# A change to a kernel

A Trainium2 kernel in raw Bass. Each change is traced through the code before it is run; then its result is given, and at the end why.

## The inputs

From the reference program:

~~~python
kernel_name = 'mk_decoder_postln_d1_seqx_r4_4de6a4'
~~~

The reference program's inputs, by name, type and shape:

~~~text
x: float32 [4, 512, 512]
itok_BxS_13_99985: int32 [4, 512]
ctx_2048: float32 [4, 512, 512]
L0_attn_Wq: float32 [512, 512]
L0_attn_Wk: float32 [512, 512]
L0_attn_Wv: float32 [512, 512]
L0_attn_Wo: float32 [512, 512]
L0_attn_Wg1: float32 [512, 32]
L0_attn_Wg2: float32 [32, 512]
L0_attn_norm_weight: float32 [512]
L0_ffn_gate_weight: float32 [128, 512]
L0_ffn_gate_up_proj: float32 [48, 384, 512]
L0_ffn_down_proj: float32 [48, 512, 192]
L0_ffn_old_to_new: int32 [128]
~~~

## The kernel

This version passes the check below. Parts that the changes do not touch are left out, as marked.

~~~python
from contextlib import ExitStack
import numpy as np
import concourse.bass as bass
from concourse import mybir
F32 = mybir.dt.float32
F32R = mybir.dt.float32r
BF16 = mybir.dt.bfloat16
F16 = mybir.dt.float16
I32 = mybir.dt.int32
U32 = mybir.dt.uint32
ALU = mybir.AluOpType
ACT = mybir.ActivationFunctionType
AX = mybir.AxisListType
P = 128
D = 512
KC = D // P
NB, SEQ = 4, 512
CH = SEQ // P
TOK = NB * SEQ
NT = TOK // P
H, HD = 16, 32
# ... lines 22 to 28 left out
SLOT_T = NT + E1 - 1
SLOTS = SLOT_T * P
W_PARTS = 7
OLD, E2, TOPK = 128, 48, 8
HALF_D = D // 2
FI = 192
CAP = 192
HALF = CAP // 2
NA, NBB = 12, 16
GE = 8
# ... lines 39 to 41 left out
NG = E2 // GE
ROW = D + E2
PIECES = [(j, j + 2) for j in range(0, NT - 2, 2)] + [(NT - 2, NT - 1), (NT - 1, NT)]
# ... lines 45 to 50 stand in the diff
TAKEN = -3e38
ATTN_PACK = [("eye", P, (P,)), ("cos", P, (CH, HD)), ("sin", P, (CH, HD)), ("dk", P, (H,)), ("lam", P, (G,)), ("nw", P, (KC,)),
             ("dq", P, (G, P)), ("block", P, (P,)), ("wg1", P, (KC, RANK)), ("heads", P, (HD,))]
SORT_PACK = [("before", P, (P,)), ("ids", P, (NT,)), ("tile_no", P, (SLOT_T,)), ("n_iota", P, (E2,)),
             ("ab_iota", P, (NA + NBB,)), ("place_no", HALF, (2 * GE,)), ("diag8", GE * NA, (GE,)),
             ("row_ids", P, (NT,)), ("spread", GE * NA, (HALF,)), ("own_b", HALF, (NBB // 2,)), ("rows", P, (P,))]
def pack_rows(arrays, parts):
    out = np.zeros((P, sum(int(np.prod(shape)) for _, _, shape in parts)), np.float32)
    at = 0
    for name, rows, shape in parts:
        n = int(np.prod(shape))
        out[0:rows, at:at + n] = arrays.pop(name).reshape(rows, n)
        at += n
# ... lines 64 to 100 left out
def build(nc, d):
    with ExitStack() as ctx:
        def sb(name, shape, dt=F32):
            return ctx.enter_context(nc.sbuf_tensor(name, shape, dt))
        def sem(name):
            return ctx.enter_context(nc.semaphore(name))
        def sem2(name):
            return [sem(name + "_even"), sem(name + "_odd")]
        def unpack(name, parts):
            pack = sb(name, [P, sum(int(np.prod(shape)) for _, _, shape in parts)])
            packs[name] = pack
            views, at = [], 0
# ... lines 113 to 121 left out
        def whole(t):
            return t[(slice(None),) * len(t.shape)]
        arena = sb("arena", [P, ARENA])
        cut = [0]
        def take(name, shape, dt=F32):
            words = int(np.prod(shape[1:])) * mybir.dt.size(dt) // 4
            at, cut[0] = cut[0], cut[0] + (words + 7) // 8 * 8
            assert cut[0] <= ARENA, (name, cut[0])
            part = arena[0:shape[0], at:at + words]
            if dt != F32:
                part = part.bitcast(dt)
            axes = "abcd"[:len(shape) - 1]
            if len(axes) == 1:
                return part
            return part.rearrange(f"p ({' '.join(axes)}) -> p {' '.join(axes)}", **dict(zip(axes[1:], shape[2:])))
# ... lines 137 to 140 left out
        token_of_slot_d = nc.dram_tensor("token_of_slot", (SLOTS, 1), I32, kind="Internal").ap()
        flags_d = nc.dram_tensor("flag_rows", (TOK + SPARE, E2), F32, kind="Internal").ap()
        eye, cos, sin, dk, lam, nw, dq, block_diag, wg1, heads = unpack("attn_pack", ATTN_PACK)
        before, ids, tile_no, n_iota, ab_iota, place_no, diag8, row_ids, spread, own_b, rows = unpack("sort_pack", SORT_PACK)
# ... lines 145 to 150 left out
        zero = sb("zero", [P, D])
# ... lines 152 to 204 left out
        slot_token = sb("slot_token", [P, SLOT_T], I32)
# ... lines 206 to 231 left out
        flag_rows = take("flag_rows", [P, NT, E2])
# ... lines 233 to 247 left out
        GU = KC * 2 * FI
# ... lines 249 to 259 left out
        place_token = sb("place_token", [HALF, (E2 + GE) * 2], I32)
        cut[0] = 0
        xgT = take("xgT", [P, 2, KC, CAP])
        w_col = take("w_col", [HALF, 2, 2])
        g_a = take("g_a", [P, CAP]); g_c = take("g_c", [P, CAP])
        h_a = take("h_a", [P, 2, CAP])
        h_c = take("h_c", [P, 2, CAP])
# ... lines 267 to 272 stand in the diff
        raw_flat = raw[:, :, :, :].rearrange("p e k n -> p (e k n)")
        y2_all = raw_flat.rearrange("p (j n) -> p j n", n=D)
        with ExitStack() as until_c:
            w_hi = until_c.enter_context(nc.sbuf_tensor("w_hi", [P, 4, KC, D], F32R))
            w_lo = until_c.enter_context(nc.sbuf_tensor("w_lo", [P, 4, KC, D], F32R))
        down_parts = sb("down_parts", [P, 2, 2, 2, D], F32R)
        wdn_hi = [down_parts[:, 0, k] for k in range(2)]
# ... lines 280 to 291 stand in the diff
        PT, PX, PO, PM, PS = 0, 1, 2, 3, 4
        attn_in = sem("attn_in"); late_in = sem("late_in"); sort_in = sem("sort_in"); gate_in = sem("gate_in"); ctx_in = sem("ctx_in"); weights_in = [sem("weights_in_" + str(i)) for i in range(RING)]; wo_in = sem("wo_in")
        w_high = sem("w_high"); w_split = sem("w_split"); x_high = sem("x_high"); x_split = sem("x_split")
# ... lines 295 to 301 stand in the diff
        v_copied = sem("v_copied")
        q_silu = sem("q_silu"); k_silu = sem("k_silu")
# ... lines 304 to 310 left out
        o_made = sem("o_made"); o_gated = sem("o_gated"); squared = sem("squared"); ms_made = sem("ms_made"); ms_copied = sem("ms_copied"); ms_turned = sem("ms_turned")
        ms_plus = sem("ms_plus"); rms_made = sem("rms_made"); o_normed = sem("o_normed")
# ... lines 313 to 319 stand in the diff
        x2_made = sem("x2_made")
# ... lines 321 to 327 stand in the diff
        got = [sem("got_" + str(i)) for i in range(4)]; c_turned = sem2("c_turned"); c_copied = sem("c_copied"); w_copied = sem2("w_copied")
        gu_made = sem2("gu_made"); g_made = sem("g_made"); h_made = sem("h_made")
# ... lines 330 to 336 stand in the diff
            with eng.Fori(0, NB - 1) as i:
                for c in range(2, CH):
# ... lines 339 to 343 left out
        def split_ahead(b, c):
            return not (isinstance(b, int) and b == NB - 1 and c >= 2)
# ... lines 346 to 349 left out
        def at_least(eng, s, n):
            if not (isinstance(n, int) and n <= 0):
# ... lines 352 to 386 left out
        block = ctx.enter_context(nc.Block())
        @block.sync
        def _(sp):
            sp.dma_start(xT[:, 0], d["xT"][0]).then_inc(xT_in[0], 16)
            for i, half in enumerate(HALVES):
                sp.dma_start(raw[:, 2, half], d["wqkv"][:, 2, half]).then_inc(weights_in[i], 16)
            sp.dma_start(tok_i[:, :], d["tok"]).then_inc(sort_in, 16)
            sp.dma_start(whole(packs["sort_pack"]), d["sort_pack"]).then_inc(sort_in, 16)
            for n in range(2):
                for i, half in enumerate(HALVES):
                    sp.dma_start(raw[:, n, half], d["wqkv"][:, n, half]).then_inc(weights_in[2 * (n + 1) + i], 16)
            sp.dma_start(whole(packs["attn_pack"]), d["attn_pack"]).then_inc(attn_in, 16)
# ... lines 399 to 401 left out
            sp.dma_start(whole(decay), d["decay"]).then_inc(late_in, 16)
# ... lines 403 to 405 left out
                sp.dma_start(x_res[:, c, :], d["x"][c * P:(c + 1) * P, :]).then_inc(x_in[c % 2], 16)
            sp.dma_start(gatew[:, :], d["gate_weight"]).then_inc(gate_in, 16)
# ... lines 408 to 414 stand in the diff
                    sp.dma_start(flags_d[r:r + TOK // 2, :].rearrange("(p j) n -> p (j n)", p=P), zero[:, 0:NT // 2 * E2]).then_inc(rows_cleared, 16)
                for k in range(2):
                    r = TOK + k * P
                    sp.dma_start(x1_d[r:r + P, :], zero[:, :]).then_inc(x1_kept[k], 16)
                    sp.dma_start(x2_d[r:r + P, 0:D], zero[:, :]).then_inc(rows_cleared, 16)
                    sp.dma_start(x2_d[r:r + P, D:ROW], zero[:, 0:E2]).then_inc(rows_cleared, 16)
                    sp.dma_start(y_d[r:r + P, :], zero[:, :]).then_inc(rows_cleared, 16)
                    sp.dma_start(y2_d[r:r + P, :], zero[:, :]).then_inc(rows_cleared, 16)
# ... lines 423 to 426 left out
            def a_tile(b, c, first, last):
                t = 4 * b + c
                if not first and not last:
# ... lines 430 to 432 left out
                sp.dma_start(y2_d[bass.ds(P * t, P), :], zero[:, :]).then_inc(y_cleared, 16)
                if isinstance(t, int) and t == 1:
                    spare_rows()
                    sp.wait_ge(w_split, W_PARTS)
                    sp.dma_start(whole(raw), d["ctxw"]).then_inc(ctx_in, 16)
                if not (isinstance(t, int) and t < 2):
                    store_x1(*last_of(*last_of(b, c)))
# ... lines 440 to 446 stand in the diff
                sp.dma_start(wgu[slot], d["gu"][bass.ds(n, 1)].rearrange("a p k o -> (a p) k o"), max_dma_last_dim=2048).then_inc(weights_in[slot], 16)
                sp.dma_start(wdn[slot], d["dn"][bass.ds(n, 1), 0:P, :].rearrange("a p h -> (a p) h")).then_inc(weights_in[slot], 16)
                sp.dma_start(wdn_rest[slot], d["dn"][bass.ds(n, 1), P:FI, :].rearrange("a p h -> (a p) h")).then_inc(weights_in[slot], 16)
            sp.wait_ge(x1_got[0], 32)
            sp.wait_ge(w_split, W_PARTS + E1)
            for n in range(4):
# ... lines 453 to 459 stand in the diff
            for n in range(4, RING):
                load_expert(n, n)
            with sp.Fori(0, E2 // RING - 1) as i:
                for m in range(RING):
                    sp.wait_ge(gu_made[m % 2], (RING // 2) * i + m // 2 + 1)
                    sp.wait_ge(dn_split[m % 2], (RING // 2) * i + m // 2 + 1)
                    load_expert(RING * i + m + RING, m)
            for p in range(2):
                sp.wait_ge(gu_made[p], (E2 - 4) // 2)
                sp.wait_ge(dn_split[p], (E2 - 4) // 2)
            sp.wait_ge(y_added[1], 32 * (DUAL // 2))
            for q in range(NT // 2):
                at_least(sp, y2_in[q % 2], 16 * (q // 2))
                sp.dma_start(y2_all[:, 2 * q:2 * (q + 1), :], y2_d[2 * q * P:2 * (q + 1) * P, :].rearrange("(j p) n -> p j n", p=P)).then_inc(y2_in[q % 2], 16)
            def rows_of(rows_d, q):
                lo, hi = PIECES[q]
# ... lines 476 to 482 stand in the diff
            for q in range(LAST):
                sp.wait_ge(out_made, q + 1)
                sp.dma_start(rows_of(d["out"], q), y_all[:, slice(*PIECES[q]), :]).then_inc(out_kept, 16)
            sp.wait_ge(out_kept, 16 * LAST)
        @block.tensor
        def _(pe):
# ... lines 489 to 569 left out
            def score(t):
# ... lines 571 to 573 left out
                for g in range(G):
                    for j in range(HG):
                        rows = slice(j * HD, (j + 1) * HD)
# ... lines 577 to 587 left out
            def a_tile(b, c, first, last):
# ... lines 589 to 628 left out
                if first:
                    pe.wait_ge(sort_v, 5)
# ... lines 631 to 642 left out
            pe.wait_ge(x_high, 1)
            first_project(2, 0, PX, v_made)
# ... lines 645 to 651 stand in the diff
            pe.wait_ge(attn_in, 16)
            tiles_of_a(pe, a_tile, CH - 1)
# ... lines 654 to 656 left out
            gate_low(b, c)
            turn_sums(b, c - 1)
# ... lines 659 to 665 stand in the diff
            pe.wait_ge(o_gated, t)
            pe.wait_ge(st_new, 3 * b + c)
# ... lines 668 to 683 left out
            def turn_x(p, k, place):
                pe.wait_ge(x1_got[p], 16 * (k + 1))
# ... lines 686 to 697 left out
            def turn_h(p, k, half):
                pe.wait_ge(h1_made, 2 * (2 * k + p) + half + 1)
# ... lines 700 to 732 left out
            def flags_by_token(t, group):
                pe.wait_ge(flagged, SLOT_T - BY_PE + 2 + (2 + group if t else 0))
                first, last = t == 0, t == BY_PE - 1
# ... lines 736 to 780 left out
            first, second = slice(0, GE), slice(GE, E2)
# ... lines 782 to 793 left out
            CT, CG, CY = 0, 2, 4
# ... lines 795 to 802 left out
            def c_up(p, k, slot, turn):
                pe.wait_ge(*weights_of(slot, turn))
                pe.wait_ge(c_copied, 2 * (2 * k + p + 1))
# ... lines 806 to 810 left out
                m.then_inc(gu_made[p], 1)
            def c_down(p, k):
                pe.wait_ge(dn_split[p], k + 1)
                pe.wait_ge(h_split, 2 * k + p + 1)
                at_least(pe, y_scaled[1 - p], 2 * (k + p))
                for h in range(2):
                    cols = slice(h * HALF, (h + 1) * HALF)
                    parts = [(ha_hi[:, p, cols], wdn_hi[p][:, 0, :]), (ha_hi[:, p, cols], wdn_lo[p][:, 0, :]),
                             (ha_lo[:, p, cols], wdn_hi[p][:, 0, :]), (hc[:, p, cols], wdn_hi[p][:, 1, :]),
                             (hc[:, p, cols], wdn_lo[p][:, 1, :])]
                    for i, (lhs, rhs) in enumerate(parts):
                        m = pe.matmul(ps[0:HALF, CY + h, :], lhs, rhs, start=(i == 0), stop=(i == len(parts) - 1))
                m.then_inc(dn_made[p], 1)
            def c_expert(n, p, k, left, slot, turn):
                first, last = is_first(n), left == 0
                c_up(p, k, slot, turn)
                if not last:
                    c_turn(1 - p, k + p, *next_place(slot, turn))
                if not first:
                    c_down(1 - p, k - (1 - p))
            c_turn(0, 0, 0, 0)
# ... lines 832 to 837 stand in the diff
                t = 4 * b + c
                act.wait_ge(v_made, t + 1)
                if not (isinstance(t, int) and t < 2):
                    act.wait_ge(o_made, t - 1)
                act.activation(v[:, c % 2, :], ps[:, PX, :], ACT.Copy).then_inc(v_copied, 1)
# ... lines 843 to 848 left out
            def copy_q(t):
                act.wait_ge(q_turned, t + 1)
                act.activation(whole(qT), ps[:, PT, :].rearrange("p (g t) -> p g t", g=G), ACT.Copy).then_inc(qT_copied, 1)
            def copy_g1(t):
                act.wait_ge(g1_made, t + 1)
                act.activation(g1[:, :], ps[:, PM, 0:P], ACT.Copy).then_inc(g1_copied, 1)
            def copy_sums(b, c):
# ... lines 856 to 858 left out
                act.activation(ms_rows[:, :], ps[:, PS, 0:P], ACT.Copy).then_inc(ms_copied, 1)
            def copy_k(t):
                act.wait_ge(k_turned, t + 1)
                act.activation(whole(kT), ps[:, PT, :].rearrange("p (g t) -> p g t", g=G), ACT.Copy).then_inc(kT_copied, 1)
            def gate(t):
                act.wait_ge(gate_made, t + 1)
                at_least(act, o_gated, t)
                act.activation(whole(tanh_gate), ps[:, PM, :].rearrange("p (g t) -> p g t", g=G), ACT.Tanh, scale=0.5).then_inc(gate_sig, 1)
            def high_o(t):
                act.wait_ge(o_normed, t + 1)
                at_least(act, wo_made, t)
                act.activation(whole(o_hi), whole(normed), ACT.Copy).then_inc(o_high, 1)
            def square(t):
                act.wait_ge(o_gated, t + 1)
                at_least(act, ms_made, t)
                act.activation(whole(squares), whole(gated), ACT.Square).then_inc(squared, 1)
# ... lines 875 to 895 left out
            def spread_r(b, c):
# ... lines 897 to 899 left out
                act.activation(r_wide[:, :].rearrange("p (h i) -> p h i", h=H), rms_inv[:, :].unsqueeze(2).to_broadcast([P, H, HD]),
                               ACT.Copy).then_inc(r_spread, 1)
            def high_x(b, c):
# ... lines 903 to 905 left out
                act.activation(whole(x_hi), xT[:, c % 2], ACT.Copy).then_inc(x_high, 1)
            def high_wo():
                act.wait_ge(wo_in, 16)
                act.wait_ge(attn_in, 16)
                for k in range(KC):
                    m = act.activation(w_hi[:, 3, k, :], raw[:, 3, k, :], ACT.Copy, scale=nw[:, k:k + 1])
# ... lines 912 to 918 stand in the diff
                for i, half in enumerate(HALVES):
                    act.wait_ge(weights_in[2 * at + i], 16)
                    act.activation(w_hi[:, n, half], raw[:, n, half], ACT.Copy).then_inc(w_high, 1)
# ... lines 922 to 946 left out
            def high_x1(p, k):
                act.wait_ge(xg1_turned, 2 * k + p + 1)
                at_least(act, s_made, 2 * (2 * k + p))
                act.activation(whole(x_hi).rearrange("p k t -> p (k t)"), ps[:, BT, :], ACT.Copy).then_inc(x_high, 1)
            def front(p, k):
                at_least(act, h1_made, 2 * (2 * k + p))
                for half in range(2):
                    cols = slice(half * HALF_D, (half + 1) * HALF_D)
                    act.wait_ge(s_made, 2 * (2 * k + p) + half + 1)
# ... lines 956 to 980 left out
            CT, CG, CY = 0, 2, 4
            def copy_x(p, k):
                act.wait_ge(c_turned[p], k + 1)
                act.activation(xgT[:, p, 0:2, :], ps[:, CT, 0:2 * CAP].rearrange("p (q s) -> p q s", q=2), ACT.Copy)\
                   .then_inc(c_copied, 1)
            def scale_y(p, k):
                act.wait_ge(dn_made[p], k + 1)
                act.wait_ge(w_copied[p], k + 1)
                at_least(act, y_added[p], 32 * k)
                if is_first(k):
                    act.wait_ge(y_seeded[0], 16 * (SLOT_T - SLOT_T // 2))
                    act.wait_ge(y_seeded[1], 16 * (SLOT_T // 2))
                act.activation(ye[:, p, 0, :], ps[0:HALF, CY, :], ACT.Copy, scale=w_col[:, p, 0:1]).then_inc(y_scaled[p], 1)
            def c_expert(n, p, k, left, slot, turn):
                first, last = is_first(n), left == 0
                act.wait_ge(*weights_of(slot, turn))
                at_least(act, dn_made[p], k)
                act.activation(wdn_hi[p][:, 0, :], wdn[slot], ACT.Copy)
                act.activation(wdn_hi[p][0:P // 2, 1, :], wdn_rest[slot], ACT.Copy)
                act.activation(wdn_hi[p][P // 2:P, 1, :], wdn_rest[slot], ACT.Copy).then_inc(dn_high, 1)
                act.wait_ge(gu_made[p], k + 1)
                at_least(act, h_made, 2 * (2 * k + p))
                act.activation(g_a[:, :], ps[:, CG, 0:CAP], ACT.Silu).then_inc(g_made, 1)
                act.activation(g_c[P // 2:P, :], ps[0:P // 2, CG + 1, 0:CAP], ACT.Silu).then_inc(g_made, 1)
                if not last:
                    copy_x(1 - p, k + p)
                act.wait_ge(h_made, 2 * (2 * k + p + 1))
# ... lines 1008 to 1020 stand in the diff
                    m = act.activation(y_all[:, j, :], y_all[:, j, :], ACT.Identity, bias=shift3[:, j:j + 1], scale=rstd3[:, j:j + 1])
                m.then_inc(out_made, 1)
# ... lines 1023 to 1029 stand in the diff
                dve.wait_ge(sort_v, 1)
                for e in range(E1 - 1):
                    m = dve.tensor_scalar(ge[:, e, :], tok_f[:, :], float(PER * (e + 1)), None, ALU.is_ge)
                m.then_inc(sort_v, 1)
                dve.wait_ge(sort_v, 2)
                dve.tensor_scalar(onehot[:, 0, :], ge[:, 0, :], -1.0, 1.0, ALU.mult, ALU.add)
                dve.tensor_tensor(onehot[:, 1:E1 - 1, :], ge[:, 0:E1 - 2, :], ge[:, 1:E1 - 1, :], ALU.subtract)
                dve.tensor_copy(onehot[:, E1 - 1, :], ge[:, E1 - 2, :]).then_inc(sort_v, 1)
            def place_tokens():
                dve.wait_ge(sort_p, 1)
                dve.tensor_copy(whole(total).rearrange("p e j -> p (e j)"), ps[:, PO, 64:64 + E1 * NT]).then_inc(sort_v, 1)
                dve.tensor_copy(whole(rank).rearrange("p e j -> p (e j)"), ps[:, PO, 0:E1 * NT]).then_inc(sort_v, 1)
                dve.wait_ge(sort_v, 5)
                for e in range(E1):
                    m = dve.tensor_tensor_scan(cum[:, e, :], ones[:, 0:NT], total[:, e, :], 0.0, ALU.mult, ALU.add)
                m.then_inc(sort_v, 1)
                dve.wait_ge(sort_v, 6)
                for e in range(E1):
                    m = dve.tensor_scalar(lot[:, e, :], tile_no[:, 0:NT], float(P), cum[:, e, NT - 1:NT], ALU.mult, ALU.is_lt)
                m.then_inc(sort_v, 1)
                dve.tensor_tensor(whole(rank), whole(rank), whole(cum), ALU.add).then_inc(sort_v, 1)
                dve.wait_ge(sort_v, 8)
                dve.tensor_reduce(tiles[:, :], whole(lot), AX.X, ALU.add).then_inc(sort_v, 1)
                dve.tensor_tensor(whole(rank), whole(rank), whole(total), ALU.subtract).then_inc(sort_v, 1)
                dve.wait_ge(sort_v, 10)
                dve.tensor_tensor_scan(tiles_cum[:, :], ones[:, 0:E1], tiles[:, :], 0.0, ALU.mult, ALU.add).then_inc(sort_v, 1)
                dve.wait_ge(sort_v, 11)
                dve.tensor_tensor(start[:, :], tiles_cum[:, :], tiles[:, :], ALU.subtract).then_inc(sort_v, 1)
                dve.tensor_scalar(eid_f[:, :], tile_no[:, :], tiles_cum[:, 0:1], None, ALU.is_ge).then_inc(sort_v, 1)
                dve.wait_ge(sort_v, 13)
                dve.tensor_scalar(start[:, :], start[:, :], float(P), None, ALU.mult).then_inc(sort_v, 1)
                for e in range(1, E1 - 1):
                    dve.wait_ge(sort_v, 13 + (e > 1))
                    dve.scalar_tensor_tensor(eid_f[:, :], tile_no[:, :], tiles_cum[:, e:e + 1], eid_f[:, :], ALU.is_ge, ALU.add)\
                       .then_inc(sort_v, 1)
                    dve.wait_ge(sort_v, 14 + e)
# ... lines 1066 to 1288 left out
            def route_weights(p, k, place):
# ... lines 1290 to 1305 left out
                dve.tensor_scalar(es1[:, :], es[:, :], -1.0, 1.0, ALU.mult, ALU.add).then_inc(rstep, 1)
# ... lines 1307 to 1309 left out
                dve.scalar_tensor_tensor(expo[:, :], es[:, :], 1.0, es_inv[:, :], ALU.add, ALU.mult).then_inc(rstep, 1)
# ... lines 1311 to 1319 left out
            def b_tile(j, p, k, left, place):
# ... lines 1321 to 1329 left out
                dve.tensor_tensor(r2[:, :], ps[:, BY, :], x1g[:, place, :], ALU.add).then_inc(r2_made, 1)
# ... lines 1331 to 1339 left out
                    route(*before_it(p, k))
                dve.wait_ge(rstd_made, NT + 2 * k + p + 1)
# ... lines 1342 to 1348 stand in the diff
            dve.wait_ge(tstep, 1)
            dve.tensor_copy(row_tile_f[:, :], row_tile_i[:, :]).then_inc(tstep, 1)
            dve.wait_ge(tstep, 2)
            dve.tensor_tensor(hot_row[:, :, :], row_tile_f[:, 0:BY_PE].unsqueeze(2).to_broadcast([P, BY_PE, P]),
                              rows[:, :].unsqueeze(1).to_broadcast([P, BY_PE, P]), ALU.is_equal)
            dve.tensor_tensor(own_tile[:, :, :], row_tile_f[:, BY_PE:2 * BY_PE].unsqueeze(2).to_broadcast([P, BY_PE, NT]),
                              ab_iota[:, NA:NA + NBB].unsqueeze(1).to_broadcast([P, BY_PE, NT]), ALU.is_equal)
# ... lines 1356 to 1360 left out
            dve.tensor_copy(ab_h[:, :], ab_iota[:, :])
            dve.tensor_scalar(ids_h[:, :], row_ids[:, :], -float(TOK), None, ALU.add).then_inc(tstep, 1)
# ... lines 1363 to 1369 left out
            def mask_table(done, size=GE):
                dve.wait_ge(tab_made, done + 1)
                at_least(dve, tab_spread, done)
                dve.tensor_tensor(tab[0:size * NA, 0:size, :], ps[0:size * NA, 6, 0:size * NBB].rearrange("r (n b) -> r n b", n=size),
                                  diag8[0:size * NA, 0:size].unsqueeze(2).to_broadcast([size * NA, size, NBB]), ALU.mult).then_inc(tab_masked, 1)
            def cut_table(done, n0, size=GE):
                dve.wait_ge(tab_spread, done + 1)
                dve.tensor_tensor(own[:, 0:size, :].rearrange("r n (b h) -> r n b h", h=2),
                                  ps[0:HALF, 7, 0:size * NBB].rearrange("r (n b h) -> r n b h", n=size, h=2),
                                  own_b[:, :].unsqueeze(1).unsqueeze(3).to_broadcast([HALF, size, NBB // 2, 2]), ALU.mult).then_inc(tab_step, 1)
                dve.wait_ge(tab_step, 3 * done + 1)
                dve.tensor_reduce(at_place[:, 0:2 * size].rearrange("r (n h) -> r n h", h=2),
                                  own[:, 0:size, :].rearrange("r n (b h) -> r n h b", h=2), AX.X, ALU.add).then_inc(tab_step, 1)
                dve.wait_ge(tab_step, 3 * done + 2)
                dve.scalar_tensor_tensor(spare_place[:, 0:2 * size], at_place[:, 0:2 * size], 0.0, place_no[:, 0:2 * size],
                                         ALU.is_equal, ALU.mult).then_inc(tab_step, 1)
# ... lines 1386 to 1415 left out
            def one_hots_b(g, n0=0, size=GE, halves=(0, 1)):
                for half in halves:
                    js = slice(half * NT // 2, (half + 1) * NT // 2)
# ... lines 1419 to 1421 left out
            def one_hots_a(g, n0=0, size=GE):
                shape = [P, NT, size, NA]
                dve.tensor_tensor(hot_a[:, :, n0:n0 + size, :], part_of(a_h, g, n0, size).unsqueeze(3).to_broadcast(shape),
                                  ab_h[:, 0:NA].unsqueeze(1).unsqueeze(1).to_broadcast(shape), ALU.is_equal).then_inc(hot_parts, 1)
            def hot_ids(done, n0=0, size=GE):
                dve.wait_ge(hot_parts, done + 1)
                dve.tensor_tensor(hot_id[:, :, n0:n0 + size, :].rearrange("p j n a -> p j (n a)"),
                                  hot_a[:, :, n0:n0 + size, :].rearrange("p j n a -> p j (n a)"),
                                  ids_h[:, :].unsqueeze(2).to_broadcast([P, NT, size * NA]), ALU.mult).then_inc(hot_made, 1)
            def between(g, m):
# ... lines 1432 to 1450 left out
                if m == 4:
                    one_hots_a(g + 2)
# ... lines 1453 to 1459 stand in the diff
            one_hots_b(0, 0, FIRST)
# ... lines 1461 to 1472 left out
            CT, CG, CY = 0, 2, 4
            LO, HI = slice(0, P // 2), slice(P // 2, P)
            def copy_x(p, k):
                dve.wait_ge(c_turned[p], k + 1)
                dve.tensor_copy(xgT[:, p, 2:4, :], ps[:, CT + 1, 0:2 * CAP].rearrange("p (q s) -> p q s", q=2))\
                   .then_inc(c_copied, 1)
            def keep_w(n, p, k, place):
                dve.wait_ge(c_turned[p], k + 1)
                at_least(dve, y_scaled[p], 2 * k)
                dve.tensor_copy(w_col[:, p, :], xg[:, place, :, bass.ds(n + D, 1)].rearrange("p h a -> p (h a)")).then_inc(w_copied[p], 1)
            def scale_y(p, k):
                dve.wait_ge(dn_made[p], k + 1)
                dve.wait_ge(w_copied[p], k + 1)
                at_least(dve, y_added[p], 32 * k)
                if is_first(k):
                    dve.wait_ge(y_seeded[0], 16 * (SLOT_T - SLOT_T // 2))
                    dve.wait_ge(y_seeded[1], 16 * (SLOT_T // 2))
                dve.tensor_scalar(ye[:, p, 1, :], ps[0:HALF, CY + 1, :], w_col[:, p, 1:2], None, ALU.mult).then_inc(y_scaled[p], 1)
            def c_expert(n, p, k, left, slot, turn):
                first, last = is_first(n), left == 0
                dve.wait_ge(dn_high, 2 * k + p + 1)
                dve.tensor_tensor(wdn_lo[p][:, 0, :], wdn[slot], wdn_hi[p][:, 0, :].bitcast(F32), ALU.subtract)
                dve.tensor_tensor(wdn_lo[p][LO, 1, :], wdn_rest[slot], wdn_hi[p][rest_rows[slot], 1, :].bitcast(F32), ALU.subtract)\
                   .then_inc(dn_split[p], 1)
                dve.wait_ge(g_made, 2 * (2 * k + p) + 1)
                at_least(dve, dn_made[p], k)
                dve.tensor_tensor(h_a[:, p, :], ps[:, CG, CAP:2 * CAP], g_a[:, :], ALU.mult).then_inc(h_made, 1)
                dve.wait_ge(g_made, 2 * (2 * k + p) + 2)
                dve.tensor_tensor(h_c[HI, p, :], ps[HI, CG + 1, 0:CAP], g_c[HI, :], ALU.mult).then_inc(h_made, 1)
                if not last:
                    copy_x(1 - p, k + p)
# ... lines 1504 to 1531 stand in the diff
                dve.wait_ge(stat_made, NT + SLOT_T + q + 1)
                for j in range(lo, hi):
# ... lines 1534 to 1537 left out
                dve.tensor_scalar(ve3[:, lo:hi], mv3[:, lo:hi, 1], LN_EPS, None, ALU.add).then_inc(ve_made, 1)
                if q:
                    shift_of(q - 1)
            shift_of(LAST - 1)
        @block.gpsimd
        def _(pool):
            pool.memset(minus_half[:, :], -0.5).then_inc(setup, 1)
            def decay_k(b, c):
                pool.wait_ge(k_rotated, 4 * b + c + 1)
                at_least(pool, add_made, 3 * b + max(c - 1, 0))
                pool.tensor_tensor(k_dec[:, c % 2, :].rearrange("p (h i) -> p h i", h=H), k_rot[:, :].rearrange("p (h i) -> p h i", h=H),
                                   dk[:, :].unsqueeze(2).to_broadcast([P, H, HD]), ALU.mult).then_inc(k_decayed, 1)
            def rstd1_of(b, c):
# ... lines 1551 to 1553 left out
                pool.tensor_scalar(ve1[:, :], mv1[:, 1:2], 1.0, LN_EPS, ALU.mult, ALU.add).then_inc(ve_made, 1)
# ... lines 1555 to 1598 left out
            def gather(j, p, k, place):
# ... lines 1600 to 1602 left out
                pool.indirect_dma_start(out=x1g[:, place, :], out_offset=None, in_=x1_d,
                                        in_offset=bass.IndirectOffsetOnAxis(ap=slot_token[:, j:j + 1].bitcast(U32), axis=0)).then_inc(x1_got[p], 16)
# ... lines 1605 to 1616 left out
            def scatter_flags(j, p, k, place):
# ... lines 1618 to 1620 left out
                pool.indirect_dma_start(out=flags_d, out_offset=bass.IndirectOffsetOnAxis(ap=slot_token[:, j:j + 1].bitcast(U32), axis=0),
                                        in_=flags[:, place, :], in_offset=None).then_inc(flags_kept[p], 16)
            def b_tile(j, p, k, left, place):
# ... lines 1624 to 1627 left out
                pool.tensor_scalar(ve2[:, :], mv2[:, 1:2], 1.0, LN_EPS, ALU.mult, ALU.add).then_inc(ve_made, 1)
                pool.wait_ge(ve_made, NT + 2 * k + p + 1)
                pool.tensor_tensor(rstd2[:, :], ve2[:, :], minus_half[:, 0:1], ALU.pow).then_inc(rstd_made, 1)
                if is_later(j):
                    scatter_flags(j - 2, p, k - 1, (place - 2) % 4)
# ... lines 1633 to 1639 stand in the diff
            gather(0, 0, 0, 0)
            gather(1, 1, 0, 1)
# ... lines 1642 to 1650 left out
            def c_gather(n):
                p, k, place = n % 2, n // 2, n % 4
                at_least(pool, w_copied[p], k - 1)
# ... lines 1654 to 1660 left out
            def c_scatter(n, p, k):
                at_least(pool, y_added[p], 32 * k)
                if n > DUAL:
                    pool.wait_ge(y_added[1 - p], 32 * (k + p))
                pool.wait_ge(y_scaled[p], 2 * (k + 1))
                settle(pool)
                for h in range(2):
                    pool.indirect_dma_start(out=y2_d if p and n < DUAL else y_d, out_offset=bass.IndirectOffsetOnAxis(ap=place_token[:, 2 * n + h:2 * n + h + 1].bitcast(U32), axis=0),
                                            in_=ye[:, p, h, :], in_offset=None, compute_op=ALU.add).then_inc(y_added[p], 16)
            pool.wait_ge(x2_kept[0], 16 * (SLOT_T - SLOT_T // 2))
            pool.wait_ge(x2_kept[1], 16 * (SLOT_T // 2))
            pool.wait_ge(place_made, 1)
            for n in range(FIRST):
                c_gather(n)
            pool.wait_ge(place_made, 2)
            c_gather(2)
            for n in range(E2):
                if n + 3 < E2:
                    if (n + 3) % GE == 0:
                        pool.wait_ge(place_made, (n + 3) // GE + 2)
                    c_gather(n + 3)
                if n == 1:
# ... lines 1683 to 1700 stand in the diff
                pool.tensor_tensor(rstd3[:, lo:hi], ve3[:, lo:hi], minus_half[:, 0:hi - lo], ALU.pow).then_inc(rstd_made, 1)
def kernel(**inputs):
# ... lines 1703 to 1705 left out
    x = a["x"].reshape(TOK, D)
    def rows(w):
# ... lines 1708 to 1710 left out
    arrays = {
        "x": x,
        "xT": x.reshape(NT, P, KC, P).transpose(0, 3, 2, 1),
        "wqkv": np.stack([rows(a["L0_attn_W" + n]) for n in "qkv"], 1),
# ... lines 1715 to 1735 left out
~~~

## The check

Each version is built for the chip and then run in the instruction-level simulator with its race detector on. The run must end, and the outputs must be finite and agree with the reference within bounds. A version can fail by a data race, a semaphore race, a deadlock, NaN or inf, wrong values, a read of memory that it has not written, or a refusal by the build. The simulator fills memory that was never written with NaN and refuses most reads of bytes that still belong to an earlier tile.

## Change 1, to the kernel above

~~~diff
--- before.py
+++ after.py
@@ -45,6 +45,8 @@
 LAST = len(PIECES)
 SPARE = 2 * P
 BY_PE = 2
+KEPT = 2
+EARLY = 4
 ARENA = 75 * 256
 HALVES = (slice(0, KC // 2), slice(KC // 2, KC))
 NEG = -1e30
@@ -267,6 +269,7 @@
         ye = take("ye", [HALF, 2, 2, D])
         stat3 = take("stat3", [P, NT, 6]); mv3 = take("mv3", [P, NT, 2]); ve3 = take("ve3", [P, NT]); rstd3 = take("rstd3", [P, NT])
         shift3 = take("shift3", [P, NT])
+        token_kept = take("token_kept", [P, 3]); token_in_tile = take("token_in_tile", [P, 3, NT])
         assert cut[0] <= b_end
         cut[0] = ARENA - NT * D
         y_all = take("y_all", [P, NT, D])
@@ -280,12 +283,19 @@
         wdn_lo = [down_parts[:, 1, k] for k in range(2)]
         xg_flat = sb("xg", [P, 4 * 2 * ROW])
         xg = xg_flat[0:HALF, :].rearrange("p (a h n) -> p a h n", a=4, h=2)
-        mid_flat = sb("mid_flat", [P, 3 * (GU + D) + 2 * D])
+        with ExitStack() as until_kept:
+            mid_flat = until_kept.enter_context(nc.sbuf_tensor("mid_flat", [P, 3 * (GU + D) + 2 * D], F32))
+        hot_token_all = sb("hot_token", [P, 3, NT, P], F32R)
+        hot_token = [hot_token_all[:, block] for block in range(3)]
         at_mid = lambda s: mid_flat[:, (GU + D) * s:(GU + D) * (s + 1)]
         up_at = [raw_flat[:, GU * s:GU * (s + 1)] for s in range(4)] + [at_mid(s)[:, 0:GU] for s in range(3)] + [late_flat[:, 0:GU]]
         wdn = [raw_flat[:, 4 * GU + D * s:4 * GU + D * (s + 1)] for s in range(4)] + [at_mid(s)[:, GU:] for s in range(3)] + [late_flat[:, GU:GU + D]]
         rest_at = [late_flat[:, GU + D * s:GU + D * (s + 1)] for s in (1, 2)] + [mid_flat[:, 3 * (GU + D) + D * s:3 * (GU + D) + D * (s + 1)] for s in range(2)]
         wgu = [z.rearrange("p (k o) -> p k o", k=KC) for z in up_at]
+        kept_y = arena[:, 0:3 * D].rearrange("p (b n) -> p b n", b=3)
+        kept_hi = [wdn_hi[0][:, 0, :], wdn_hi[0][:, 1, :], wdn_hi[1][:, 0, :]]
+        kept_lo = [wdn_lo[0][:, 0, :], wdn_lo[0][:, 1, :], wdn_lo[1][:, 0, :]]
+        KEPT_BANKS = (0, 1, 2, 3, 6, 7, 4, 5)
         rest_rows = [(slice(P // 2, P), slice(0, P // 2))[s % 2] for s in range(RING)]
         wdn_rest = [rest_at[s // 2][rest_rows[s], :] for s in range(RING)]
         ps = ctx.enter_context(nc.psum_tensor("ps", [P, 8, 512], F32))
@@ -295,7 +305,7 @@
         o_high = sem("o_high")
         xT_in = sem2("xT_in")
         x_in = sem2("x_in")
-        setup = sem("setup"); zeroed = sem("zeroed"); sort_v = sem("sort_v"); sort_p = sem("sort_p")
+        setup = sem("setup"); sort_v = sem("sort_v"); sort_p = sem("sort_p")
         slot_sorted = sem("slot_sorted"); slots_cleared = sem("slots_cleared"); slots_named = sem("slots_named"); name_set = sem("name_set")
         rows_cleared = sem("rows_cleared")
         v_made = sem("v_made"); q_made = sem("q_made"); k_made = sem("k_made")
@@ -313,7 +323,7 @@
         r_spread = sem("r_spread"); r_turned = sem("r_turned"); oT_copied = sem("oT_copied"); wo_made = sem("wo_made")
         r1_made = sem("r1_made"); stat_made = sem("stat_made"); mv_made = sem("mv_made")
         ve_made = sem("ve_made"); rstd_made = sem("rstd_made"); x1_made = sem("x1_made"); x1_kept = sem2("x1_kept")
-        slot_token_in = sem("slot_token_in"); x1_got = sem2("x1_got")
+        slots_in = sem("slots_in"); x1_got = sem2("x1_got")
         xg1_turned = sem("xg1_turned"); xg1_copied = sem("xg1_copied"); s_made = sem("s_made")
         s_silu = sem("s_silu"); h1_made = sem("h1_made"); h1_turned = sem("h1_turned"); h1_copied = sem("h1_copied")
         y1_made = sem("y1_made"); r2_made = sem("r2_made")
@@ -321,7 +331,7 @@
         x2_turned = sem("x2_turned"); x2T_copied = sem("x2T_copied"); lg_made = sem("lg_made")
         router_v = sem("router_v"); rstep = sem("weights_v"); es_made = sem("es_made"); routed = sem("routed"); x2_kept = sem2("x2_kept")
         pick_v = sem("pick_v"); flagged = sem("flagged"); flags_kept = sem2("flags_kept")
-        flags_in = sem("flags_in"); flags_turned = sem("flags_turned"); tab_v = sem("tab_v"); pos_made = sem("pos_made"); hot_made = sem("hot_made")
+        flags_turned = sem("flags_turned"); tab_v = sem("tab_v"); pos_made = sem("pos_made"); hot_made = sem("hot_made")
         tab_made = sem("tab_made"); tab_spread = sem("tab_spread"); place_made = sem("place_made")
         tstep = sem("place_v"); hot_parts = sem("hot_parts")
         tab_masked = sem("tab_masked"); tab_step = sem("tab_step"); passed = sem("passed")
@@ -330,7 +340,7 @@
         dn_made = sem2("dn_made"); dn_split = sem2("dn_split"); dn_high = sem("dn_high"); h_high = sem("h_high"); h_split = sem("h_split"); y_scaled = sem2("y_scaled"); y_added = sem2("y_added"); y_seeded = sem2("y_seeded"); y_cleared = sem("y_cleared")
         r3_too = sem("r3_too"); r3_made = sem("r3_made"); y2_in = sem2("y2_in")
         y_in = [sem("y_in_" + str(i)) for i in range(3)]; shift_made = sem("shift_made")
-        out_made = sem("out_made"); out_kept = sem("out_kept")
+        kept_made = sem("kept_made"); kept_added = sem("kept_added"); out_made = sem("out_made"); out_kept = sem("out_kept")
         def tiles_of_a(eng, step, upto=CH):
             for c in range(2):
                 step(0, c, c == 0, False)
@@ -408,7 +418,7 @@
             sp.dma_start(o2n_i[:, :], d["o2n"]).then_inc(gate_in, 16)
             sp.wait_ge(late_in, 16 * (KC + 2))
             sp.dma_start(token_of_slot_d.rearrange("(p j) a -> p (j a)", p=P), spare_i[:, :]).then_inc(slots_cleared, 16)
-            sp.wait_ge(zeroed, 1)
+            sp.wait_ge(setup, 3)
             def spare_rows():
                 for k in range(2):
                     r = k * TOK // 2
@@ -440,7 +450,7 @@
                     sp.dma_start(x_res[:, c % 2, :], d["x"][bass.ds(P * t, P), :]).then_inc(x_in[c % 2], 16)
             tiles_of_a(sp, a_tile)
             sp.wait_ge(slots_named, 16 * NT)
-            sp.dma_start(slot_token[:, :], token_of_slot_d.rearrange("(p j) a -> p (j a)", p=P)).then_inc(slot_token_in, 16)
+            sp.dma_start(slot_token[:, :], token_of_slot_d.rearrange("(p j) a -> p (j a)", p=P)).then_inc(slots_in, 16)
             store_x1(NB - 1, CH - 2)
             store_x1(NB - 1, CH - 1)
             def load_expert(n, slot):
@@ -453,7 +463,7 @@
                 load_expert(n, n)
             sp.wait_ge(flags_kept[0], 16 * (SLOT_T - SLOT_T // 2 - 1))
             sp.wait_ge(flags_kept[1], 16 * (SLOT_T // 2 - 1))
-            sp.dma_start(whole(flag_rows), flags_d[0:TOK, :].rearrange("(p j) n -> p j n", j=NT)).then_inc(flags_in, 16)
+            sp.dma_start(whole(flag_rows), flags_d[0:TOK, :].rearrange("(p j) n -> p j n", j=NT)).then_inc(slots_in, 16)
             sp.wait_ge(y1_made, SLOT_T)
             sp.wait_ge(s_made, 2 * SLOT_T)
             sp.wait_ge(got[FIRST - 1], 32)
@@ -476,7 +486,9 @@
                 return rows_d[lo * P:hi * P, :].rearrange("(j p) n -> p j n", p=P)
             sp.wait_ge(place_made, NG + 1)
             for p in range(2):
-                sp.wait_ge(y_added[p], 32 * (E2 // 2))
+                sp.wait_ge(y_added[p], 32 * (E2 - KEPT) // 2)
+                sp.wait_ge(gu_made[p], E2 // 2)
+                sp.wait_ge(dn_split[p], E2 // 2)
             for q in range(LAST):
                 at_least(sp, y_in[q % 3], 16 * (q // 3))
                 sp.dma_start(y_all[:, slice(*PIECES[q]), :], rows_of(y_d, q)).then_inc(y_in[q % 3], 16)
@@ -645,7 +657,7 @@
             first_project(0, 2, PS + 2, q_made)
             first_project(1, 4, PS + 3, k_made)
             pe.wait_ge(sort_v, 3)
-            pe.wait_ge(setup, 2)
+            pe.wait_ge(setup, 3)
             flat = onehot[:, :, :].rearrange("p e j -> p (e j)")
             pe.matmul(ps[:, PO, 0:E1 * NT], before, flat, start=True, stop=True)
             pe.matmul(ps[:, PO, 64:64 + E1 * NT], ones[:, :], flat, start=True, stop=True).then_inc(sort_p, 1)
@@ -659,7 +671,7 @@
             turn_k(t)
             gate_high(t)
             score(t)
-            pe.wait_ge(zeroed, 1)
+            pe.wait_ge(setup, 3)
             pe.wait_ge(gate_sig, NT)
             keep_warm(PM, 4)
             turn_r(b, c - 1, k_silu, NT)
@@ -832,6 +844,28 @@
             keep_warm(CG + 1, 2)
             experts(pe, c_expert, between)
             c_down(1, E2 // 2 - 1)
+            def kept_product(j, block, start=False, stop=False):
+                out = ps[:, KEPT_BANKS[j % 8], :]
+                pe.matmul(out, hot_token[block][:, j, :], kept_hi[block], start=start, stop=False)
+                return pe.matmul(out, hot_token[block][:, j, :], kept_lo[block], start=False, stop=stop)
+            pe.wait_ge(c_copied, 2 * E2)
+            pe.wait_ge(h_made, 2 * E2)
+            pe.wait_ge(place_made, NG + 1)
+            pe.wait_ge(hot_made, NG + 2)
+            pe.wait_ge(h_split, E2 + 1)
+            for j in range(6):
+                kept_product(j, 0, start=True)
+            pe.wait_ge(hot_made, NG + 4)
+            pe.wait_ge(h_split, E2 + 3)
+            for j in range(6):
+                kept_product(j, 2)
+                kept_product(j, 1, stop=True).then_inc(kept_made, 1)
+            for j in range(6, NT):
+                if j >= 8:
+                    pe.wait_ge(kept_added, j - 7)
+                kept_product(j, 0, start=True)
+                kept_product(j, 2)
+                kept_product(j, 1, stop=True).then_inc(kept_made, 1)
         @block.scalar
         def _(act):
             def copy_v(b, c):
@@ -912,7 +946,7 @@
                 m.then_inc(w_high, 1)
             def high_ctx(e):
                 act.activation(w_hi[:, e], raw[:, e], ACT.Copy).then_inc(w_high, 1)
-            act.wait_ge(setup, 2)
+            act.wait_ge(setup, 3)
             act.activation(warm[:, :], minus_half[:, :], ACT.Silu)
             high_x(0, 0)
             for at, n in enumerate((2, 0, 1)):
@@ -1008,13 +1042,24 @@
                 act.activation(ha_hi[:, p, :], h_a[:, p, :], ACT.Copy)
                 act.activation(hc[0:P // 2, p, :], h_c[P // 2:P, p, :], ACT.Copy)
                 act.activation(hc_hi[P // 2:P, p, :], h_c[P // 2:P, p, :], ACT.Copy).then_inc(h_high, 1)
-                if not first:
+                if last:
+                    keep_rows(0)
+                elif not first:
                     scale_y(1 - p, k - (1 - p))
+            def keep_rows(p):
+                act.wait_ge(dn_made[p], E2 // 2)
+                act.wait_ge(w_copied[p], E2 // 2)
+                act.activation(kept_y[0:HALF, 2 * p, :], ps[0:HALF, CY, :], ACT.Copy, scale=w_col[:, p, 0:1])
+                act.activation(kept_y[HALF:P, 2 * p, :], ps[P // 2:HALF, CY + 1, :], ACT.Copy, scale=w_col[P // 2:HALF, p, 1:2]).then_inc(y_scaled[p], 1)
+                act.wait_ge(y_scaled[p], E2)
+                act.activation(kept_hi[2 * p], kept_y[:, 2 * p, :], ACT.Copy).then_inc(h_high, 1)
+                if p:
+                    act.activation(kept_hi[1], kept_y[:, 1, :], ACT.Copy).then_inc(h_high, 1)
             for p in range(2):
                 act.activation(wdn_lo[p][P // 2:P, 1, :], zero[P // 2:P, :], ACT.Copy)
             copy_x(0, 0)
             experts(act, c_expert)
-            scale_y(1, E2 // 2 - 1)
+            keep_rows(1)
             for q in range(LAST):
                 act.wait_ge(shift_made, q + 1)
                 for j in range(*PIECES[q]):
@@ -1023,7 +1068,7 @@
         @block.vector
         def _(dve):
             dve.memset(ones[:, :], 1.0).then_inc(setup, 1)
-            dve.memset(zero[:, :], 0.0).then_inc(zeroed, 1)
+            dve.memset(zero[:, :], 0.0).then_inc(setup, 1)
             def sort_tokens():
                 dve.wait_ge(sort_in, 32)
                 dve.tensor_copy(tok_f[:, :], tok_i[:, :]).then_inc(sort_v, 1)
@@ -1342,7 +1387,7 @@
                 at_least(dve, x2_kept[p], 16 * (k - 1))
                 at_least(dve, y_seeded[p], 16 * (k - 1))
                 dve.tensor_scalar(x2o[:, place, 0:D], r2[:, :], mv2[:, 0:1], rstd2[:, 0:1], ALU.subtract, ALU.mult).then_inc(x2_made, 1)
-            dve.wait_ge(slot_token_in, 16)
+            dve.wait_ge(slots_in, 16)
             last_slots = slot_token[:, SLOT_T - BY_PE:SLOT_T]
             dve.tensor_single_scalar(row_tile_i[:, 0:BY_PE], last_slots, 4, ALU.arith_shift_right)
             dve.tensor_single_scalar(row_tile_i[:, BY_PE:2 * BY_PE], last_slots, NT - 1, ALU.bitwise_and).then_inc(tstep, 1)
@@ -1453,7 +1498,7 @@
                 if m == 7:
                     hot_ids(g + 3)
             first, second = slice(0, GE), slice(GE, E2)
-            dve.wait_ge(flags_in, 16)
+            dve.wait_ge(slots_in, 32)
             dve.wait_ge(tstep, 4)
             so_far(first, 0)
             places(first, 0, 4)
@@ -1504,28 +1549,73 @@
                 dve.wait_ge(h_high, 2 * k + p + 1)
                 dve.tensor_tensor(ha_lo[:, p, :], h_a[:, p, :], ha_hi[:, p, :].bitcast(F32), ALU.subtract)
                 dve.tensor_tensor(hc[HI, p, :], h_c[HI, p, :], hc_hi[HI, p, :].bitcast(F32), ALU.subtract).then_inc(h_split, 1)
-                if not first:
+                if last:
+                    keep_rows(0)
+                elif not first:
                     scale_y(1 - p, k - (1 - p))
                 if not last:
                     keep_w(n + 1, 1 - p, k + p, (slot + 1) % 4)
+                if isinstance(n, int) and E2 - 4 <= n < E2 - 1:
+                    if n == E2 - 4:
+                        kept_tokens()
+                    one_hot_tokens(n - (E2 - 4), p, k)
+            def kept_tokens():
+                dve.wait_ge(place_made, NG + 1)
+                for p in range(2):
+                    at = 2 * (E2 - KEPT + p)
+                    dve.tensor_copy(token_kept[0:HALF, 2 * p:2 * p + 1], place_token[:, at:at + 1])
+                    dve.tensor_copy(token_kept[HALF:P, 2 * p:2 * p + 1], place_token[P // 2:HALF, at + 1:at + 2])
+                    m = dve.tensor_copy(token_kept[p * P // 2:(p + 1) * P // 2, 1:2], place_token[0:P // 2, at + 1:at + 2])
+                m.then_inc(tab_v, 1)
+                dve.wait_ge(tab_v, 5)
+                for i in range(3):
+                    m = dve.scalar_tensor_tensor(token_in_tile[:, i, :], ab_iota[:, NA:NA + NT], -float(P), token_kept[:, i:i + 1].to_broadcast([P, NT]),
+                                                 ALU.mult, ALU.add)
+                m.then_inc(tab_v, 1)
+                dve.wait_ge(tab_v, 6)
+            def one_hot_tokens(block, p, k):
+                dve.wait_ge(gu_made[p], k + 1)
+                for half in range(2):
+                    js = slice(half * NT // 2, (half + 1) * NT // 2)
+                    m = dve.tensor_tensor(hot_token[block][:, js, :], token_in_tile[:, block, js].unsqueeze(2).to_broadcast([P, NT // 2, P]),
+                                          rows[:, :].unsqueeze(1).to_broadcast([P, NT // 2, P]), ALU.is_equal)
+                m.then_inc(hot_made, 1)
+            def keep_rows(p):
+                dve.wait_ge(dn_made[p], E2 // 2)
+                dve.wait_ge(w_copied[p], E2 // 2)
+                dve.tensor_scalar(kept_y[p * P // 2:(p + 1) * P // 2, 1, :], ps[0:P // 2, CY + 1, :], w_col[0:P // 2, p, 1:2], None, ALU.mult)\
+                   .then_inc(y_scaled[p], 1)
+                for block in (0, 2, 1)[p:2 * p + 1]:
+                    dve.wait_ge(h_high, E2 + 1 + (0, 2, 1)[block])
+                    dve.tensor_tensor(kept_lo[block], kept_y[:, block, :], kept_hi[block].bitcast(F32), ALU.subtract).then_inc(h_split, 1)
             copy_x(0, 0)
             keep_w(0, 0, 0, 0)
             places(second, BY + 1, 10)
             experts(dve, c_expert, between)
-            scale_y(1, E2 // 2 - 1)
+            keep_rows(1)
             def shift_of(q):
                 js = slice(*PIECES[q])
                 dve.wait_ge(rstd_made, NT + SLOT_T + q + 1)
                 dve.scalar_tensor_tensor(shift3[:, js], mv3[:, js, 0], -1.0, rstd3[:, js], ALU.mult, ALU.mult).then_inc(shift_made, 1)
+            dve.wait_ge(y2_in[0], 4 * NT)
+            dve.wait_ge(y2_in[1], 4 * NT)
+            for j in range(EARLY):
+                dve.wait_ge(kept_made, j + 1)
+                dve.tensor_tensor(y2_all[:, j, :], y2_all[:, j, :], ps[:, KEPT_BANKS[j], :], ALU.add).then_inc(kept_added, 1)
             for q in range(LAST):
-                dve.wait_ge(y_in[q % 3], 16 * (q // 3 + 1))
-                dve.wait_ge(y2_in[0], 4 * NT)
-                dve.wait_ge(y2_in[1], 4 * NT)
                 lo, hi = PIECES[q]
-                dve.tensor_tensor(y_all[:, lo, :], y_all[:, lo, :], y2_all[:, lo, :], ALU.add).then_inc(r3_made, 1)
-                dve.wait_ge(r3_made, q + 1)
-                if hi - lo == 2:
+                if lo < EARLY:
+                    dve.wait_ge(y_in[q % 3], 16 * (q // 3 + 1))
+                    dve.wait_ge(kept_added, lo + 1)
+                    dve.tensor_tensor(y_all[:, lo, :], y_all[:, lo, :], y2_all[:, lo, :], ALU.add).then_inc(r3_made, 1)
+                    dve.wait_ge(r3_made, q + 1)
                     dve.wait_ge(r3_too, q + 1)
+                else:
+                    for j in range(lo, hi):
+                        dve.wait_ge(r3_too, j + 1 - EARLY // 2)
+                        dve.wait_ge(kept_made, j + 1)
+                        dve.tensor_tensor(y_all[:, j, :], y_all[:, j, :], ps[:, KEPT_BANKS[j % 8], :], ALU.add).then_inc(kept_added, 1)
+                    dve.wait_ge(kept_added, hi)
                 for j in range(lo, hi):
                     m = dve.bn_stats(stat3[:, j, :], y_all[:, j, :])
                 m.then_inc(stat_made, 1)
@@ -1633,7 +1723,7 @@
                     if left:
                         scatter_x2(j - 2, p, k - 1, (place - 2) % 4)
                         seed_y(j - 2, p, k - 1, (place - 2) % 4)
-            pool.wait_ge(slot_token_in, 16)
+            pool.wait_ge(slots_in, 16)
             pool.wait_ge(rows_cleared, 4 * 16 * SPARE // P + 32)
             pool.wait_ge(x1_kept[0], 16 * (NT // 2 + 1))
             pool.wait_ge(x1_kept[1], 16 * (NT // 2 + 1))
@@ -1683,18 +1773,20 @@
                     pool.wait_ge(y_cleared, 16 * NT)
                     pool.wait_ge(y_seeded[0], 16 * (SLOT_T - SLOT_T // 2))
                     pool.wait_ge(y_seeded[1], 16 * (SLOT_T // 2))
-                if n:
+                if 0 < n <= E2 - KEPT:
                     c_scatter(n - 1, *before_it(n % 2, n // 2))
-            c_scatter(E2 - 1, 1, E2 // 2 - 1)
             def last_sum(q):
                 pool.wait_ge(y_in[q % 3], 16 * (q // 3 + 1))
                 pool.wait_ge(y2_in[0], 4 * NT)
                 pool.wait_ge(y2_in[1], 4 * NT)
-                j = PIECES[q][0] + 1
-                pool.tensor_tensor(y_all[:, j, :], y_all[:, j, :], y2_all[:, j, :], ALU.add).then_inc(r3_too, 1)
+                lo, hi = PIECES[q]
+                if lo < EARLY:
+                    pool.wait_ge(kept_added, hi)
+                for j in range(lo + 1 if lo < EARLY else lo, hi):
+                    pool.tensor_tensor(y_all[:, j, :], y_all[:, j, :], y2_all[:, j, :], ALU.add).then_inc(r3_too, 1)
             last_sum(0)
             for q, (lo, hi) in enumerate(PIECES):
-                if q + 1 < LAST and PIECES[q + 1][1] - PIECES[q + 1][0] == 2:
+                if q + 1 < LAST:
                     last_sum(q + 1)
                 pool.wait_ge(ve_made, NT + SLOT_T + q + 1)
                 settle(pool)
~~~

### Trace

1. Hunks in order.
- Constants `KEPT = 2`, `EARLY = 4`.
- Arena: `token_kept` and `token_in_tile`, 8 + 48 words, under `assert cut[0] <= b_end`.
- `mid_flat` is released and `hot_token` allocated in its place. `kept_y` views arena words 0 to 1535; `kept_hi`/`kept_lo` view `wdn_hi`/`wdn_lo`; `KEPT_BANKS` is added.
- Semaphores: `zeroed` folds into `setup`, `slot_token_in` and `flags_in` become `slots_in`; `kept_made`, `kept_added` are new.
- SP: waits before the `y_all` loads.
- PE: `kept_product` over 16 tiles and 8 banks.
- ACT: `keep_rows` replaces the last two `scale_y` calls.
- DVE: `kept_tokens`, `one_hot_tokens`, `keep_rows`, and a new final sum.
- Pool: experts 46 and 47 are no longer scattered; `last_sum` covers more tiles.

2. `setup`. Visible increments are `ones` (1), `zero` (1) and `minus_half` (1). Every printed wait becomes 3, the total, so no subset can satisfy one. Unseen waits on it cannot be judged.

3. `slots_in`. Can the flag DMA's increments satisfy `wait_ge(slots_in, 16)`? SP issues that DMA after `flags_kept` waits. Those count Pool scatters, which Pool issues after its own wait for 16, and their flags come from DVE work that follows DVE's wait for 16. The second DMA therefore follows both waits, and 32 needs both. Two names go and two come, so the semaphore total is unchanged.

4. `hot_token` over `mid_flat`. GU = 4*2*192 = 1536, so `mid_flat` has 3*2048 + 1024 = 7168 words. `hot_token` has 3*16*128 = 6144. Block i covers words 2048*i to 2048*i+2047, which is exactly ring slot 4+i. The rest areas begin at 6144 and are untouched. Experts 44, 45, 46 sit in slots 4, 5, 6, as their last occupants. Block 0 is written at the end of DVE's `c_expert(44)`, after `gu_made[0]` >= 23 (PE is done with `wgu`), after `dn_high` (ACT is done with `wdn`) and after DVE's own read. Blocks 1 and 2 repeat this for 45 and 46. No printed SBUF allocation follows that could fall on the freed tail.

5. Row packing. For p=0, `kept_y` block 0 gets half 0 rows 0:96 and half 1 rows 64:96 at partitions 96:128; block 2 does this for expert 47. Block 1 gets half 1 rows 0:64 of both experts at 0:64 and 64:128. `token_kept` is built with the same ranges from columns `at` = 92 and 94, and all 128 partitions of its three columns are written before use. `token_in_tile` = token - 128*j. Comparing with `rows` selects token%128 in tile token//128, matching `"(j p) n -> p j n"`. Spare tokens, at least 2048, give at least 128 even at j=15 and match nothing.

6. `tab_v` waits of 5 and 6. These need exactly four earlier increments, which stand in omitted lines; undecided. `hot_made` needs NG+1 = 7 earlier ones. The first group is split in two and `hot_ids(g + 3)` serves group g+2, giving 8. The three blocks then make 9, 10, 11, and PE waits for 8 and 10, one short each; its `h_split` waits are for increments that DVE makes after all three blocks.

7. `kept_y` over `xgT`. `xgT` is 2*4*192 = 1536 words, exactly `kept_y`; `w_col` starts after it. Could PE still read `xgT` for expert 47? Both writers wait `dn_made[0]` >= 24. PE issues `c_up(1, 23)` before `c_down(0, 23)`, and the Trainium skill's TensorE page says matmuls complete in program order. Closed.

8. `kept_hi`/`kept_lo`. Block 0 is written after `dn_made[0]` = 24; blocks 2 and 1 after `dn_made[1]` = 24. Both come after the `c_down` that read those weights. `y_scaled[p]`: 23 scatter experts give 46, and ACT and DVE add one each, 48 = E2. `h_high` runs 49 (block 0), 50 (block 2), 51 (block 1). DVE waits 49, 50, 51, since `(0, 2, 1)[1:3]` is (2, 1). `h_split` follows as 49, 50, 51. PE waits 49 and 51.

9. Cycles around `keep_rows(0)`. ACT waits for `y_scaled[0]` = 48, needing DVE's `keep_rows(0)`; DVE reaches it after `h_high` 48, already given by ACT. `c_down(1, 23)` waits `y_scaled[0]` >= 48, which both engines supply without it. No cycle.

10. Do ACT and DVE collide in bank CY+1? ACT reads `ps[P // 2:HALF, CY + 1, :]`, partitions 64:96, and DVE reads `ps[0:P // 2, CY + 1, :]`, 0:64, perhaps simultaneously. The Trainium skill's PSUM page reports that two engines in one bank run clean in different quadrants. Quadrant 2 against quadrants 0 and 1 is disjoint.

11. PE banks. Tiles 0 to 5 use 0, 1, 2, 3, 6, 7. `c_copied` 96 frees 0 and 1, `h_made` 96 frees 2 and 3 (including ACT's Silu reads, through `g_made`), and `place_made` 7 stands for 6 and 7. Tiles 6 and 7 use 4 and 5, after `h_split` 51, which follows DVE's and ACT's reads of CY for expert 47. Tile 8 reuses bank 0 after `kept_added` 1; tile 15 reuses bank 5 after `kept_added` 8. Each bank has one open group, started once.

12. Final sums. PIECES: seven pairs, then (14,15), (15,16). `r3_too`: q=0 gives 1, q=1 gives 2, then one per tile. For j=4 DVE waits 3, for j=15 it waits 14, the count after those sums. `kept_added` is 4 after the early tiles and j+1 after tile j, so the wait on `hi` is exact. Pool reads early `y2_all` tiles after `kept_added` 2 and 4, and DVE waits `lo + 1`. Pool runs `last_sum(q+1)` before waiting `ve_made` for q, so DVE never lacks it. PE's wait at j=8 needs only the first early add. No cycle.

13. SP loads. Scatters cover 0 to 45, 23 per parity, so `y_added` reaches 736 = 32*46//2. Could loading `y_all` destroy `place_token` before DVE copies it? `dn_split[1]` = 24 is incremented by DVE in `c_expert(47)`, after `kept_tokens` in `c_expert(44)`. Closed. The printed C-phase takes, with the 56 new words, end near word 5000, and `y_all` starts at 19200 - 8192 = 11008. `b_end` is in omitted lines.

14. `isinstance(n, int)` for 44 to 46 needs an unrolled tail of `experts`, which is omitted. If those were loop registers PE would hang; the printed tests on integer `n` elsewhere are consistent with an unrolled tail.

15. Weighing. No printed line gives a fault. The riskiest access is `kept_y` over `xgT`, closed by `wait_ge(dn_made[p], E2 // 2)` after the in-order `c_up`. Residual risk lies in the `tab_v` count, `b_end` and the tail of `experts`. The forecast is a pass.

Verdict before the run: it passes the check (chance of passing: 79 in 100).

### Result

The version passed the check. It also gave the right result on a Trainium2 chip.

## Why change 1 passed

A near version failed with a data race:

~~~text
RaceCondition: Single-core race (core 0)
WRITE(arena) without proper synchronization with prior op READ(arena) which is PE instruction #4364, but this WRITE is only synchronized with PE instructions through #4363. The current op is SDMA packets on HWDGE queue of SP (qSPDynamicHW) engines 0,1,2,3,4,5,6,7,8,9,10,11,12,13,14,15 (#254 on engine 0).
Prior Instruction I-4669 :  PE Matmult wait:S[h_made]>=94 out=[dt.float32@ps_set+1024:[[4096, 128], [1, 192]]] in=[dt.float32@arena_set+768:[[19200, 128], [1, 192]], dt.float32@arena_set+15328:[[19200, 128], [1, 128]]] start_tensor_calc=True stop_tensor_calc=False tile_size=(128, 128) tile_position=(0, 0) 
[cut]
~~~

From that version to this one:

~~~diff
--- before.py
+++ after.py
@@ -488,4 +488,6 @@
             for p in range(2):
                 sp.wait_ge(y_added[p], 32 * (E2 - KEPT) // 2)
+                sp.wait_ge(gu_made[p], E2 // 2)
+                sp.wait_ge(dn_split[p], E2 // 2)
             for q in range(LAST):
                 at_least(sp, y_in[q % 3], 16 * (q // 3))
~~~

The fragile place is the SP load into `y_all`, which fills arena words 11008 to 19199. `wait_ge(y_added[p], 32 * (E2 - KEPT) // 2)` now stops at 736 per parity, so it says nothing about expert 47, which is no longer scattered.

The near version's message shows the consequence. The racing matmul reads arena word 768, which is `xgT` for parity 1, and word 15328, inside `y_all`. It writes PSUM word 1024 (bank 2, `CG`) after `h_made` 94, as expert 47's up-projection would. Its weights use slot 7, `late_flat[:, 0:GU]`. That `late_flat` lies in the arena is not printed, but the message's address implies it. The load overwrites those weights while PE may still read them.

The added `sp.wait_ge(gu_made[p], E2 // 2)` holds the load until expert 47's up-projection is done. `sp.wait_ge(dn_split[p], E2 // 2)` likely does the same for `wdn[7]`, also in `late_flat`: DVE reads it before that increment, and ACT before `dn_high`. The near version lacks both waits and its message names only the PE read, so no run shown tests that second wait alone. Before the change, `y_added` up to `32 * (E2 // 2)` covered both, since expert 47's scatter came last.

The rule comes from the code and message: SP may refill a buffer that another engine reads only after a wait or a barrier that covers that engine's last read.

The trace in hindsight. No step reached the decisive risk in full. Step 13 examined the right load, but closed `dn_split` for `place_token` and never asked about expert 47's slot-7 weights under `y_all`. Its question was also idle: `place_token = sb("place_token", ...)` is a tensor of its own outside the arena, so the load into `y_all` cannot write it. Step 15 named `kept_y` over `xgT` as riskiest; its closing through `dn_made` and matmul order is sound.

Step 3 is sound about the waits on `slots_in`, but miscounts in "Two names go and two come". Three go (`zeroed`, `slot_token_in`, `flags_in`) and three come (`slots_in`, `kept_made`, `kept_added`); the total stays unchanged.

Steps 6, 13 and 14 rested on left-out lines: the earlier `tab_v` and `hot_made` increments, `b_end`, and the tail of `experts`. The pass settles these as far as the check goes, except the `hot_made` count: `h_split` 49 comes after all three blocks, so here a `hot_made` wait that is too low passes too.

To carry over. When a change drops the last iterations from a completion count, list every buffer that the old count protected, including weight slots sharing bytes with the new destination, and find a wait on each one's last reader.
